# A change to a kernel

A Trainium2 kernel in raw Bass. Each change is traced through the code before it is run; then its result is given, and at the end why.

## The inputs

From the reference program:

~~~python
kernel_name = 'mk_flamingo_gated_d1_seqx_r4_4ac406'
~~~

The reference program's inputs, by name, type and shape:

~~~text
x: float32 [128, 128, 256]
ctx_1024: float32 [128, 128, 256]
fside_Bx16xSxS2_0: float32 [128, 16, 128, 128]
g_xattn: float32 [1]
g_ffn: float32 [1]
L0_xattn_Wq: float32 [256, 256]
L0_xattn_bq: float32 [256]
L0_xattn_Aq: float32 [8, 256]
L0_xattn_Bq: float32 [256, 8]
L0_xattn_Wk: float32 [256, 256]
L0_xattn_bk: float32 [256]
L0_xattn_Ak: float32 [8, 256]
L0_xattn_Bk: float32 [256, 8]
L0_xattn_Wv: float32 [256, 256]
L0_xattn_bv: float32 [256]
L0_xattn_Av: float32 [8, 256]
L0_xattn_Bv: float32 [256, 8]
L0_ffn_Wg: float32 [256, 8]
L0_ffn_bg: float32 [8]
L0_ffn_W1: float32 [8, 256, 256]
L0_ffn_b1: float32 [8, 256]
L0_ffn_W2: float32 [8, 256, 256]
L0_ffn_b2: float32 [8, 256]
~~~

## The kernel

This version passes the check below. Parts that the changes do not touch are left out, as marked.

~~~python
from contextlib import ExitStack
import concourse.bass as bass
from concourse import mybir
F32 = mybir.dt.float32
I32 = mybir.dt.int32
BF16 = mybir.dt.bfloat16
ALU = mybir.AluOpType
ACT = mybir.ActivationFunctionType
AX = mybir.AxisListType
P = 128
N = 128
HID = 256
KC = HID // P
HEADS = 16
# ... lines 15 to 19 left out
TOKENS = N * P
U = 8
FT = 256
HALVES = FT // P
# ... lines 24 to 26 left out
LIST = EXPERTS * TOKENS + TILES * FT
PAIRS = [(0, 0), (0, 1), (0, 2), (1, 0), (1, 1), (2, 0)]
ROWS = D * len(PAIRS)
CELL = 32
# ... lines 31 to 35 left out
class At:
    def __init__(self, i, k, width):
        self.i, self.k, self.width = i, k, width
    def slot(self, m):
        return self.k % m
    def n(self, mul=1, add=0):
        v = self.k * mul + add
        return self.i * (self.width * mul) + v
    def per(self, m, mul=1, add=0):
        v = (self.k // m) * mul + add
        return self.i * (self.width // m * mul) + v
    def minus(self, lag):
        return At(self.i, self.k - lag, self.width)
    def reached(self, least):
        return not isinstance(self.i, int) or self.i * self.width + self.k >= least
# ... lines 51 to 59 left out
def flamingo_block(nc, x, ctx_in, bias, g_xattn, g_ffn, wqT, bq, aq, bqT, wkT, bk, ak, bkT, wvT, bv, av, bvT,
                   wg, bg, w1, w2, b2, consts, row_consts, ids_const, out):
    ctx = ExitStack()
    with ctx:
        def sb(name, shape, dt=F32):
            return ctx.enter_context(nc.sbuf_tensor(name, shape, dt))
        def sem(name):
            return ctx.enter_context(nc.semaphore(name))
        x2_dram = nc.dram_tensor("x2_dram", (TOKENS, HID), F32, kind="Internal").ap()
        list_dram = nc.dram_tensor("list_dram", (LIST, 1), I32, kind="Internal").ap()
# ... lines 70 to 76 stand in the diff
        iota = cst[:, C_IOTA:C_IOTA + 32].rearrange("p (j e) -> p j e", e=EXPERTS)
        ebase = cst[:, C_BASE:C_BASE + 32].rearrange("p (j e) -> p j e", e=EXPERTS)
        W = {w: sb(f"w{w}", [P, KC, HID]) for w in "qkv"}
        A = {w: sb(f"a{w}", [RANK, HID]) for w in "qkv"}
        B = {w: sb(f"b{w}", [RANK, HID]) for w in "qkv"}
        bq_col = sb("bq_col", [P, KC])
        bk_col = sb("bk_col", [P, KC])
        bv_row = sb("bv_row", [1, HID])
# ... lines 85 to 88 left out
        x_sb = sb("x_sb", [P, 8, HID])
        ctx_sb = sb("ctx_sb", [P, 4, HID])
        sc = sb("sc", [P, 4, HEADS * P])
        xn = sb("xn", [P, 2, HID])
        XT = sb("XT", [P, 2, 2 * KC, 2 * P])
        F = {w: sb(f"f{w}", [P, KC * 2 * P]) for w in "qk"}
        REST = {w: sb(f"rest{w}", [P, KC * 2 * P]) for w in "qk"}
        PART = {w: sb(f"part{w}", [P, 3, KC * 2 * P], BF16) for w in "qk"}
        ST = {w: sb(f"st{w}", [ROWS, 2, HEADS, 2 * P], BF16) for w in "qk"}
        V = sb("V", [P, 8, HEADS, CELL])
        PT = sb("PT", [P, 2, HEADS * P])
        OT = sb("OT", [P, HEADS // 4 * P])
        negmax = sb("negmax", [P, 2, HEADS])
        rden = sb("rden", [P, HEADS])
        x2 = sb("x2", [P, 2, HID])
        xn2 = sb("xn2", [P, 2, HID])
        x2T = sb("x2T", [P, 2, KC, P])
        st, mv = sb("st", [P, 2, 6]), sb("mv", [P, 2, 2])
        ve, rs = sb("ve", [P, 2, 1]), sb("rs", [P, 2, 1])
        L = sb("L", [P, 4, EXPERTS])
        lmax, key, pick = sb("lmax", [P, 4]), sb("key", [P, 4, EXPERTS]), sb("pick", [P, 4])
        OH = sb("OH", [P, 4, EXPERTS])
# ... lines 111 to 117 stand in the diff
        zero8 = sb("zero8", [1, EXPERTS])
        end = sb("end", [1, EXPERTS])
        past = sb("past", [1, TILES, EXPERTS])
        ptn = sb("ptn", [1, TILES, EXPERTS])
        e_f, s_f, b_f, ec_f = (sb(t, [1, TILES]) for t in ("e_f", "s_f", "b_f", "ec_f"))
        tile_e = sb("tile_e", [1, TILES], I32)
        tile_b = sb("tile_b", [1, TILES], I32)
        ids = sb("ids", [P, 8, HALVES], I32)
        idc = sb("idc", [P, 4, HALVES], I32)
        old_sc = sc[:].rearrange("p s c -> p (s c)")
        xg = old_sc[:, 0:8 * FT * KC].rearrange("p (s a h) -> p s a h", s=8, a=HALVES)
        w2_sb = old_sc[:, 8 * FT * KC:12 * FT * KC].rearrange("p (s w) -> p s w", s=4)
        xgn = sb("xgn", [P, 2, HALVES, HID])
        xgT = sb("xgT", [P, 2, KC, FT])
        hT = sb("hT", [P, 2, KC, FT])
        w1_sb = sb("w1_sb", [P, 4, KC * HID + KC])
        b2_sb = sb("b2_sb", [1, 4, HID])
        stg, mvg = sb("stg", [P, HALVES, 6]), sb("mvg", [P, HALVES, 2])
        veg, rsg = sb("veg", [P, HALVES]), sb("rsg", [P, HALVES])
        og = sb("og", [P, 2, HALVES, HID])
        bank = [ctx.enter_context(nc.psum_tensor(f"bank{i}", [P, 512], F32)) for i in range(8)]
        b_s, b_t = bank[0:2], bank[2:4]
        b_o, b_x, b_vk, b_q = bank[4], bank[5], bank[6], bank[7]
# ... lines 141 to 143 left out
        s_set = sem("s_set")
        s_list0 = sem("s_list0")
        s_setp, s_setd, s_seta, s_setg = sem("s_setp"), sem("s_setd"), sem("s_seta"), sem("s_setg")
        x_in = [sem(f"x_in{i}") for i in range(8)]
        ctx_inn = [sem(f"ctx_in{i}") for i in range(4)]
        bias_in = [sem(f"bias_in{i}") for i in range(4)]
        st_ok, mv_ok = [sem(f"st_ok{i}") for i in range(2)], [sem(f"mv_ok{i}") for i in range(2)]
        ve_ok, rs_ok, xn_ok, xn2_ok = (sem(t) for t in ("ve_ok", "rs_ok", "xn_ok", "xn2_ok"))
        xt_ready, xt_evac = sem("xt_ready"), sem("xt_evac")
        v_ready, v_evac = sem("v_ready"), sem("v_evac")
        q_ready, q_evac, k_ready, k_evac = sem("q_ready"), sem("q_evac"), sem("k_ready"), sem("k_evac")
        p0_ok, p1_ok, rest_ok, p2_ok = sem("p0_ok"), sem("p1_ok"), sem("rest_ok"), sem("p2_ok")
        qk_in = [sem(f"qk_in{i}") for i in range(2)]
        s_ready, s_used, max_ok, sub_ok = sem("s_ready"), sem("s_used"), sem("max_ok"), sem("sub_ok")
        tr_ready, pt_ready = sem("tr_ready"), sem("pt_ready")
        o_ready, o_used = sem("o_ready"), sem("o_used")
        ot_ready, ot_evac = sem("ot_ready"), sem("ot_evac")
        rden_ok, x2_ok = sem("rden_ok"), sem("x2_ok")
        x2_out = [sem(f"x2_out{i}") for i in range(2)]
        x2t_ready, x2t_evac = sem("x2t_ready"), sem("x2t_evac")
# ... lines 164 to 171 stand in the diff
        w2_in = [sem(f"w2_in{i}") for i in range(4)]
        idc_ok = sem("idc_ok")
        xg_in = [sem(f"xg_in{i}") for i in range(8)]
        stg_ok, mvg_ok, veg_ok, rsg_ok, xgn_ok = (sem(t) for t in ("stg_ok", "mvg_ok", "veg_ok", "rsg_ok", "xgn_ok"))
        gt_ready, gt_evac, h_ready, h_ok, y_ready, og_ok = (
            sem(t) for t in ("gt_ready", "gt_evac", "h_ready", "h_ok", "y_ready", "og_ok"))
        og_out = [sem(f"og_out{i}") for i in range(2)]
        SETUP_DMAS = 20
        x_seq = x.rearrange("(a n) s h -> n s (a h)", a=1)
        ctx_seq = ctx_in.rearrange("(a n) s h -> n s (a h)", a=1)
# ... lines 182 to 189 stand in the diff
        def seq(i, k, lag):
            t = At(i, k - lag, U)
            if isinstance(i, int) and not 0 <= i * U + k - lag < N:
                return None
            return t
        def tile(i, k, lag):
            t = At(i, k - lag, FU)
            if isinstance(i, int) and not 0 <= i * FU + k - lag < TILES:
                return None
            return t
        def norms_at(i, k):
            which = [n for n, lag in enumerate((-5, 2)) if seq(i, k, lag)]
            return (which[0], which[-1] + 1) if which else None
        @block.sync
        def _(sp):
            def load(dst, src):
                sp.dma_start(dst, src).then_inc(s_set, 16)
            load(cst[:], consts)
            load(row[:], row_consts)
            load(ids4[:], ids_const)
            for w, wt, a, b in (("q", wqT, aq, bqT), ("k", wkT, ak, bkT), ("v", wvT, av, bvT)):
                load(W[w][:], wt)
                load(A[w][:], a)
                load(B[w][:], b)
            load(bq_col[:], bq)
# ... lines 215 to 221 left out
            sp.wait_ge(s_setg, 1)
            sp.dma_start(list_dram.rearrange("(p c) o -> p (c o)", p=P), empty[:]).then_inc(s_list0, 16)
            def step(i, k):
                t = seq(i, k, -6)
                if t:
                    if t.reached(4):
                        sp.wait_ge(xt_ready, t.n(1, -3))
                        sp.nop(nofuse=True)
                    sp.dma_start(ctx_sb[:, t.slot(4), :], ctx_seq[t.n()]).then_inc(ctx_inn[t.slot(4)], 16)
                    if t.reached(8):
                        sp.wait_ge(x2_ok, t.n(1, -7))
                        sp.nop(nofuse=True)
                        sp.wait_ge(xn_ok, t.n(1, -7))
                        sp.nop(nofuse=True)
                    sp.dma_start(x_sb[:, t.slot(8), :], x_seq[t.n()]).then_inc(x_in[t.slot(8)], 16)
                t = seq(i, k, -2)
                if t and t.slot(2) == 0:
                    pair = t.k // 2 % 2
                    sp.wait_ge(p2_ok, t.per(2, 2, 2))
                    sp.nop(nofuse=True)
                    if t.reached(4):
                        sp.wait_ge(s_ready, t.n(4, -8))
                    sp.nop(nofuse=True)
                    for w, which in (("q", 0), ("k", 1)):
                        for r, parts in enumerate(PAIRS):
                            sp.dma_start(ST[w][D * r:D * r + D, pair].rearrange("d (h c) t -> d h (c t)", c=KC),
                                         PART[w][:, parts[which], :]).then_inc(qk_in[pair], 16)
                t = seq(i, k, 2)
                if t:
                    sp.wait_ge(x2_ok, t.n(1, 1))
                    sp.nop(nofuse=True)
                    sp.dma_start(x2_seq[t.n()], x2[:, t.slot(2), :]).then_inc(x2_out[t.slot(2)], 16)
                t = seq(i, k, -3)
                if t:
                    if t.reached(4):
                        sp.wait_ge(tr_ready, t.n(4, -12))
                        sp.nop(nofuse=True)
                    for h in range(0, HEADS, 8):
# ... lines 260 to 268 stand in the diff
                if t:
                    if t.reached(8):
                        sp.wait_ge(og_out[t.slot(2)], t.per(2, 16 * HALVES, -48 * HALVES))
                        sp.nop(nofuse=True)
                    b = sp.value_load(tile_b[0:1, bass.ds(t.n(), 1)], min_val=0, max_val=LIST - FT)
                    sp.dma_start(ids[:, t.slot(8), :],
                                 list_dram[bass.ds(b, FT), :].rearrange("(p a) o -> p (a o)", p=P)
                                 ).then_inc(ids_in[t.slot(8)], 16)
                t = tile(i, k, -2)
                if t:
                    if t.reached(4):
                        sp.wait_ge(y_ready, t.n(1, -3))
                        sp.nop(nofuse=True)
                    e = sp.value_load(tile_e[0:1, bass.ds(t.n(), 1)], min_val=0, max_val=EXPERTS - 1)
                    sp.dma_start(w1_sb[:, t.slot(4)], w1[e]).then_inc(w1_in[t.slot(4)], 16)
                    sp.dma_start(w2_sb[:, t.slot(4)], w2[e]).then_inc(w2_in[t.slot(4)], 16)
                    sp.dma_start(b2_sb[:, t.slot(4)], b2[bass.ds(e, 1), :]).then_inc(w2_in[t.slot(4)], 16)
            run_steps(sp, FFIRST, FLAST, FU, FLOOP, fstep)
            for q in og_out:
                sp.wait_ge(q, 16 * HALVES * TILES // 2)
        @block.gpsimd
        def _(pool):
            nc.gpsimd.memset(empty[:], NO_TOKEN).then_inc(s_setg, 1)
            nc.gpsimd.memset(V[:], 1.0).then_inc(s_setg, 1)
            pool.wait_ge(s_setd, 9)
            pool.wait_ge(s_list0, 16)
            def subtract_max(t, h):
                pool.wait_ge(max_ok, t.n(2, h + 1))
# ... lines 297 to 334 stand in the diff
            def fstep(i, k):
                t = tile(i, k, -3)
                if t:
                    pool.wait_ge(idc_ok, t.n(1, 1))
                    if t.reached(8):
                        pool.wait_ge(og_ok, t.n(1, -7))
                    pool.nop(nofuse=True)
                    for a in range(HALVES):
                        nc.gpsimd.indirect_dma_start(
# ... lines 344 to 354 stand in the diff
                    pool.nop(nofuse=True)
                    for a in range(HALVES):
                        nc.gpsimd.indirect_dma_start(
# ... lines 358 to 363 stand in the diff
            mm = nc.tensor.matmul
            pe.wait_ge(s_set, 16 * SETUP_DMAS)
            for n, w in enumerate("qkv"):
                for c in range(KC):
                    ins = mm(bank[n][:, c * HID:(c + 1) * HID], A[w][:, c * P:(c + 1) * P], B[w][:],
                             start=True, stop=True)
            ins.then_inc(s_setp, 1)
            pe.wait_ge(s_setd, 9)
            def scores(t, q):
                pair, tok = t.k // 2 % 2, P * t.slot(2)
                if q == 0 and t.slot(2) == 0:
                    pe.wait_ge(qk_in[pair], t.per(4, 32 * len(PAIRS), 32 * len(PAIRS)))
                if q >= 2 or t.reached(1):
                    pe.wait_ge(s_used, t.n(4, q - 1))
                for h in range(4 * q, 4 * q + 4):
                    col = h % 8 * KC + h // 8
                    ins = mm(b_s[q % 2][:, P * (h % 4):P * (h % 4) + P], ST["q"][:, pair, col, tok:tok + P],
                             ST["k"][:, pair, col, tok:tok + P], start=True, stop=True)
                ins.then_inc(s_ready, 1)
            def turn(t, q):
                if q % 2 == 0:
                    pe.wait_ge(sub_ok, t.n(2, q // 2 + 1))
                if q >= 2 or t.reached(1):
                    pe.wait_ge(pt_ready, t.n(4, q - 1))
                for h in range(4):
                    o = 512 * q + P * h
# ... lines 390 to 396 stand in the diff
                if prev:
                    turn(prev, 0)
                if fin:
                    pe.wait_ge(pt_ready, fin.n(4, 4))
                    if fin.reached(1):
                        pe.wait_ge(ot_evac, fin.n())
                    pe.wait_ge(xt_evac, nxt.n() if nxt else N)
                    for h in range(HEADS):
                        j = h % 4
                        ins = mm(b_x[CELL * j:CELL * j + CELL, P * (h // 4):P * (h // 4) + P],
# ... lines 407 to 416 stand in the diff
                if fin:
                    pe.wait_ge(ot_evac, fin.n(1, 1))
                    for g in range(HEADS // 4):
                        ins = nc.tensor.transpose(b_o[:, P * g:P * g + P], OT[:, P * g:P * g + P], ident)
                if gate:
                    pe.wait_ge(x2t_evac, gate.n(1, 1))
                    for c in range(KC):
                        ins = mm(log_ps, x2T[:, gate.slot(2), c, :], wg_sb[:, c, :],
                                 start=(c == 0), stop=(c == KC - 1))
                grp = seq(i, k, 5)
                if grp and grp.slot(4) == 3:
                    pe.wait_ge(cnt_ok, grp.per(4, 4, 4))
                    mm(pos_ps, tri, OH[:], start=True, stop=False)
                    ins = mm(pos_ps, ones, CNT[:, 0:4, :], start=False, stop=True)
                if ins:
                    ins.then_inc(o_ready, 1)
                if nxt:
                    pe.wait_ge(xn_ok, nxt.n(1, 1))
                    pe.wait_ge(ctx_inn[nxt.slot(4)], nxt.per(4, 16, 16))
                    if nxt.reached(1):
                        pe.wait_ge(xt_evac, nxt.n())
                    if fin:
                        pe.wait_ge(ot_evac, fin.n(1, 1))
                    for c in range(KC):
                        nc.tensor.transpose(b_x[:, c * P:c * P + P],
                                            xn[:, nxt.slot(2), c * P:c * P + P], ident)
                    for c in range(KC):
                        ins = nc.tensor.transpose(b_x[:, (KC + c) * P:(KC + c) * P + P],
                                                  ctx_sb[:, nxt.slot(4), c * P:c * P + P], ident)
                    ins.then_inc(xt_ready, 1)
                if cur:
# ... lines 448 to 462 stand in the diff
                    if nxt.reached(1):
                        pe.wait_ge(v_evac, nxt.n())
                    if nxt.reached(2):
                        pe.wait_ge(k_evac, nxt.per(2))
                    mm(b_vk[:, 0:HID], ones[0:1, :], bv_row[:], start=True, stop=False)
                    for c in range(KC):
                        ins = mm(b_vk[:, 0:HID], XT[:, pair, KC + c, tok:tok + P], W["v"][:, c, :],
                                 start=False, stop=(c == KC - 1))
                    ins.then_inc(v_ready, 1)
                if cur:
                    scores(cur, 3)
                if prev:
                    turn(prev, 3)
                if nxt and nxt.slot(2) == 1:
                    if nxt.reached(2):
                        pe.wait_ge(q_evac, nxt.per(2))
                    if old:
                        pe.wait_ge(x2t_evac, old.n(1, 1))
                    for o in range(KC):
                        for c in range(KC):
# ... lines 483 to 494 stand in the diff
            def fstep(i, k):
                t = tile(i, k, 0)
                if t:
                    pe.wait_ge(gt_evac, t.n(1, 1))
                    pe.wait_ge(w1_in[t.slot(4)], t.per(4, 16, 16))
                    if t.reached(2):
                        pe.wait_ge(h_ok, t.n(1, -1))
                    for o in range(KC):
                        for c in range(KC):
                            ins = mm(bank[2 + t.slot(2)][:, FT * o:FT * o + FT],
                                     w1_sb[:, t.slot(4), c * HID + o * P:c * HID + o * P + P],
                                     xgT[:, t.slot(2), c, :], start=(c == 0), stop=(c == KC - 1))
                    ins.then_inc(h_ready, 1)
                t = tile(i, k, 1)
                if t:
                    pe.wait_ge(h_ok, t.n(1, 1))
                    pe.wait_ge(w2_in[t.slot(4)], t.per(4, 32, 32))
                    if t.reached(2):
                        pe.wait_ge(og_ok, t.n(1, -1))
                    for a in range(HALVES):
                        y_half = bank[6 + t.slot(2)][:, HID * a:HID * a + HID]
                        mm(y_half, ones[0:1, :], b2_sb[:, t.slot(4), :], start=True, stop=False)
                        for c in range(KC):
                            ins = mm(y_half, hT[:, t.slot(2), c, a * P:a * P + P],
                                     w2_sb[:, t.slot(4), c * HID:c * HID + HID], start=False, stop=(c == KC - 1))
                    ins.then_inc(y_ready, 1)
                t = tile(i, k, -1)
                if t:
                    pe.wait_ge(xgn_ok, t.n(HALVES, HALVES))
                    if t.reached(2):
                        pe.wait_ge(gt_evac, t.n(1, -1))
                    for c in range(KC):
                        for a in range(HALVES):
                            o = c * FT + a * P
                            ins = nc.tensor.transpose(bank[t.slot(2)][:, o:o + P],
                                                      xgn[:, t.slot(2), a, c * P:c * P + P], ident)
                    ins.then_inc(gt_ready, 1)
            run_steps(pe, FFIRST, FLAST, FU, FLOOP, fstep)
        @block.scalar
        def _(act):
            act.wait_ge(s_set, 16 * SETUP_DMAS)
# ... lines 536 to 558 stand in the diff
                    if nxt.reached(4):
# ... lines 560 to 577 stand in the diff
                        act.wait_ge(ot_ready, nxt.n(1, -7))
# ... lines 579 to 600 stand in the diff
                if t:
                    act.wait_ge(h_ready, t.n(1, 1))
                    if t.reached(2):
                        act.wait_ge(y_ready, t.n(1, -1))
                    for o in range(KC):
                        ins = nc.scalar.activation(hT[:, t.slot(2), o, :],
                                                   bank[2 + t.slot(2)][:, FT * o:FT * o + FT], ACT.Gelu,
                                                   bias=w1_sb[:, t.slot(4), KC * HID + o:KC * HID + o + 1])
                    ins.then_inc(h_ok, 1)
                t = tile(i, k, -1)
                if t:
                    act.wait_ge(gt_ready, t.n(1, 1))
                    if t.reached(2):
                        act.wait_ge(h_ready, t.n(1, -1))
                    nc.scalar.copy(xgT[:, t.slot(2)], bank[t.slot(2)][:].rearrange("p (c t) -> p c t", t=FT)
# ... lines 616 to 618 left out
        def _(dve):
# ... lines 620 to 622 left out
            for n, w in enumerate("qkv"):
                nc.vector.scalar_tensor_tensor(out=W[w][:], in0=bank[n][:].rearrange("p (c h) -> p c h", c=KC),
                                               scalar=LORA, in1=W[w][:], op0=ALU.mult, op1=ALU.add).then_inc(s_setd, 1)
# ... lines 626 to 628 left out
            nc.vector.tensor_scalar(W["q"][:], W["q"][:], D ** -0.5, None, ALU.mult).then_inc(s_setd, 1)
            nc.vector.tensor_scalar(bq_col[:], bq_col[:], D ** -0.5, None, ALU.mult).then_inc(s_setd, 1)
            nc.vector.tensor_scalar(W["v"][:], W["v"][:], tg[:, 0:1], None, ALU.mult).then_inc(s_setd, 1)
            nc.vector.tensor_scalar(bv_row[:], bv_row[:], tg[0:1, 0:1], None, ALU.mult).then_inc(s_setd, 1)
            dve.wait_ge(s_setd, 9)
            def row_apply(src, dst, mv, rs, rs_s, done, at, free=None):
                dve.wait_ge(rs_s, at)
                if free:
                    dve.wait_ge(*free)
                nc.vector.tensor_scalar(dst, src, mv[:, 0:1], rs, ALU.subtract, ALU.mult).then_inc(done, 1)
            def add_bias(t, q):
                if q == 0:
                    dve.wait_ge(bias_in[t.slot(4)], t.per(4, 32, 32))
# ... lines 642 to 652 left out
            def step(i, k):
                cur, done, gate, ahead = seq(i, k, 0), seq(i, k, 2), seq(i, k, 4), seq(i, k, -5)
                here = At(i, k, U)
                if cur:
                    add_bias(cur, 0)
                    add_bias(cur, 1)
                    row_max(cur, 0)
                if here.reached(2) and (gate or done or seq(i, k, 5)):
                    dve.wait_ge(o_ready, here.n(1, -1))
                    if gate:
                        if gate.slot(4) == 0 and gate.reached(4):
                            dve.wait_ge(oh_ok, gate.per(4))
                        ins = nc.vector.tensor_tensor(L[:, gate.slot(4), :], log_ps, bg_all[:], ALU.add)
                        ins.then_inc(l_ok, 1)
                    grp = seq(i, k, 5)
                    if grp and grp.slot(4) == 3:
                        g = grp.per(4, 1, 1)
                        if grp.reached(7):
                            dve.wait_ge(ids4_next, grp.per(4))
                        ins = nc.vector.tensor_tensor(where[:], pos_ps, ebase, ALU.add)
                        ins.then_inc(pos_ok, 1)
                        dve.wait_ge(pos_ok, g)
                        nc.vector.tensor_tensor(where[:], where[:], OH[:], ALU.mult).then_inc(where_ok, 1)
# ... lines 676 to 685 stand in the diff
                        nc.vector.reciprocal(rden[:], o_ps[:, :, D]).then_inc(rden_ok, 1)
                        dve.wait_ge(rden_ok, done.n(1, 1))
                        if done.reached(2):
                            dve.wait_ge(x2_out[done.slot(2)], done.per(2, 16))
                        y = x2[:, done.slot(2), :]
                        nc.vector.tensor_tensor(y.rearrange("p (h d) -> p h d", d=D), o_ps[:, :, 0:D],
                                                rden[:].unsqueeze(2).broadcast_to([P, HEADS, D]),
                                                ALU.mult).then_inc(o_used, 1)
                        dve.wait_ge(o_used, here.n(1, -1))
                        nc.vector.tensor_tensor(y, y, x_sb[:, done.slot(8), :], ALU.add).then_inc(x2_ok, 1)
                    else:
                        if gate:
                            dve.wait_ge(l_ok, gate.n(1, 1))
                        dve.sem_inc(o_used, 1)
                norms = []
                if ahead:
                    norms.append((0, ahead, x_sb[:, ahead.slot(8), :]))
                    dve.wait_ge(x_in[ahead.slot(8)], ahead.per(8, 16, 16))
# ... lines 704 to 726 left out
                if gate and gate.slot(4) == 3:
                    g = gate.per(4, 1, 1)
                    dve.wait_ge(l_ok, gate.n(1, 1))
# ... lines 730 to 744 left out
                    for j in range(4):
                        nc.vector.tensor_tensor(CNT[:, j + 1, :], CNT[:, j, :], OH[:, j, :], ALU.add).then_inc(cnt_ok, 1)
                        dve.wait_ge(cnt_ok, gate.per(4, 4, j + 1))
            run_steps(dve, FIRST, LAST, U, LOOP, step)
            made = [0]
            def link(ins):
                made[0] += 1
                ins.then_inc(s_tab, 1)
                dve.wait_ge(s_tab, made[0])
            M = TOKENS // FT
            dve.wait_ge(c_ready, 1)
            link(nc.vector.tensor_copy(cnt[:], b_o[0:1, 0:EXPERTS]))
            link(nc.vector.tensor_tensor(over[:], cnt[:].unsqueeze(2).broadcast_to([1, EXPERTS, M]),
# ... lines 758 to 760 left out
            link(nc.vector.tensor_tensor(past[:], row[:, R_J:R_J256].rearrange("p (j e) -> p j e", e=EXPERTS),
                                         end[:].unsqueeze(1).broadcast_to([1, TILES, EXPERTS]), ALU.is_ge))
            link(nc.vector.tensor_tensor(ptn[:], past[:], nt[:].unsqueeze(1).broadcast_to([1, TILES, EXPERTS]),
                                         ALU.mult))
            link(nc.vector.tensor_reduce(e_f[:], past[:], AX.X, ALU.add))
            link(nc.vector.tensor_reduce(s_f[:], ptn[:], AX.X, ALU.add))
            link(nc.vector.scalar_tensor_tensor(out=b_f[:], in0=s_f[:], scalar=float(-FT), in1=row[:, R_J256:R_END],
                                                op0=ALU.mult, op1=ALU.add))
            link(nc.vector.scalar_tensor_tensor(out=b_f[:], in0=e_f[:], scalar=float(TOKENS), in1=b_f[:],
                                                op0=ALU.mult, op1=ALU.add))
            link(nc.vector.tensor_scalar(ec_f[:], e_f[:], float(EXPERTS - 1), None, ALU.min))
# ... lines 772 to 790 stand in the diff
                    if t.reached(2):
                        dve.wait_ge(og_out[t.slot(2)], t.per(2, 16 * HALVES))
                    nc.vector.scalar_tensor_tensor(out=og[:, t.slot(2)].rearrange("p a h -> p (a h)"),
# ... lines 794 to 799 stand in the diff
                    for a in range(HALVES):
                        nc.vector.bn_stats(stg[:, a, :], xg[:, t.slot(8), a, :]).then_inc(stg_ok, 1)
                    for a in range(HALVES):
                        dve.wait_ge(stg_ok, t.n(HALVES, a + 1))
                        dve.nop(nofuse=True)
# ... lines 805 to 810 stand in the diff
    import concourse.bacc as bacc
    from concourse.bass_utils import run_bass_kernel_spmd
    a = {k: np.ascontiguousarray(v) for k, v in inputs.items()}
    def chunks(m):
        return np.ascontiguousarray(m.reshape(KC, P, -1).transpose(1, 0, 2))
    arrays = {
        "x": a["x"], "ctx_in": a["ctx_1024"], "bias": a["fside_Bx16xSxS2_0"],
        "g_xattn": a["g_xattn"].reshape(1), "g_ffn": a["g_ffn"].reshape(1),
    }
    def heads_inside(m):
        return np.ascontiguousarray(m.reshape(-1, KC, 8, D).transpose(0, 1, 3, 2).reshape(-1, HID))
    for w in "qkv":
# ... lines 823 to 825 left out
        b = b.reshape(1, HID) if w == "v" else b
# ... lines 827 to 830 left out
    w1 = np.stack([chunks(m).reshape(P, KC * HID) for m in a["L0_ffn_W1"]])
    b1 = a["L0_ffn_b1"].reshape(EXPERTS, KC, P).transpose(0, 2, 1)
    arrays["w1"] = np.ascontiguousarray(np.concatenate([w1, b1], axis=2))
    arrays["w2"] = np.stack([chunks(m).reshape(P, KC * HID) for m in a["L0_ffn_W2"]])
# ... lines 835 to 857 left out
~~~

## The check

Each version is built for the chip and then run in the instruction-level simulator with its race detector on. The run must end, and the outputs must be finite and agree with the reference within bounds. A version can fail by a data race, a semaphore race, a deadlock, NaN or inf, wrong values, a read of memory that it has not written, or a refusal by the build. The simulator fills memory that was never written with NaN and refuses most reads of bytes that still belong to an earlier tile. The race detector takes semaphore waits and drains, with what follows from them, as order. Queue order serves between TensorE's matmuls and transposes, except in the row-tile case below; on another engine it does not order a compute instruction's write after an earlier compute instruction's read, whatever the distance. It also counts as data races, when nothing orders them, two engines on one PSUM bank and 32-partition quadrant, reads included; two matmuls from different row tiles of one tiling mode into one bank and quadrant; and two Pool instructions in which different Q7 cores both read or both write the same 16 partitions, the cores being counted from each operand's start partition. A wait on an engine's compute instruction covers its earlier compute instructions. Most reads of SBUF or PSUM bytes last written under another tensor's name are refused, padding included.

## Change 1, to the kernel above

~~~diff
--- before.py
+++ after.py
@@ -70,7 +70,7 @@
         cst = sb("cst", [P, C_END])
         row = sb("row", [1, R_END])
         ids4 = sb("ids4", [P, 4])
-        ids4_i = sb("ids4_i", [P, 4], I32)
+        ids4_i = sb("ids4_i", [P, 2, 4], I32)
         empty = sb("empty", [P, LIST // P], I32)
         ident, tri, ones = cst[:, C_ID:C_ID + P], cst[:, C_TRI:C_TRI + P], cst[:, C_ONE:C_ONE + P]
         minus_half = cst[:, C_HALF:C_HALF + 1]
@@ -111,7 +111,7 @@
         CNT = sb("CNT", [P, 5, EXPERTS])
         where = sb("where", [P, 4, EXPERTS])
         slot_f = sb("slot_f", [P, 4])
-        slot_i = sb("slot_i", [P, 4], I32)
+        slot_i = sb("slot_i", [P, 2, 4], I32)
         cnt = sb("cnt", [1, EXPERTS])
         over = sb("over", [1, EXPERTS, TOKENS // FT])
         nt = sb("nt", [1, EXPERTS])
@@ -164,8 +164,8 @@
         l_ok, lmax_ok, lt_ok, key_ok, pick_ok, oh_ok, cnt0_ok, cnt_ok = (
             sem(t) for t in ("l_ok", "lmax_ok", "lt_ok", "key_ok", "pick_ok", "oh_ok", "cnt0_ok", "cnt_ok"))
         ids4_ok, ids4_next = sem("ids4_ok"), sem("ids4_next")
-        pos_ok, where_ok, slotf_ok, slot_ok, ids_out = (
-            sem(t) for t in ("pos_ok", "where_ok", "slotf_ok", "slot_ok", "ids_out"))
+        pos_ok, where_ok, slotf_ok, slot_ok = (sem(t) for t in ("pos_ok", "where_ok", "slotf_ok", "slot_ok"))
+        ids_out = [sem(f"ids_out{i}") for i in range(2)]
         c_ready, s_tab, tab_ok = sem("c_ready"), sem("s_tab"), sem("tab_ok")
         ids_in = [sem(f"ids_in{i}") for i in range(8)]
         w1_in = [sem(f"w1_in{i}") for i in range(4)]
@@ -182,8 +182,8 @@
         bias_seq = bias.rearrange("n h q k -> n q h k")
         x2_seq = x2_dram.rearrange("(n s) h -> n s h", s=P)
         out_rows = out.rearrange("n s h -> (n s) h")
-        LOOP = (1, N // U - 1)
-        FIRST, LAST = -6, N + 5
+        LOOP = (2, N // U - 1)
+        FIRST, LAST = -6, N + 8
         FLOOP = (1, TILES // FU - 1)
         FFIRST, FLAST = -5, TILES + 1
         block = ctx.enter_context(nc.Block())
@@ -260,9 +260,8 @@
                         sp.dma_start(sc[:, t.slot(4), h * P:(h + 8) * P].rearrange("p (h k) -> p h k", h=8),
                                      bias_seq[t.n(), :, h:h + 8, :]).then_inc(bias_in[t.slot(4)], 16)
             run_steps(sp, FIRST, LAST, U, LOOP, step)
-            for q in x2_out:
+            for q in x2_out + ids_out:
                 sp.wait_ge(q, 16 * (N // 2))
-            sp.wait_ge(ids_out, 16 * N)
             sp.wait_ge(tab_ok, 1)
             def fstep(i, k):
                 t = tile(i, k, -5)
@@ -297,38 +296,46 @@
                 s = sc[:, t.slot(4), 1024 * h:1024 * h + 1024].rearrange("p (h k) -> p h k", h=8)
                 m = negmax[:, t.slot(2), 8 * h:8 * h + 8].unsqueeze(2).broadcast_to([P, 8, P])
                 nc.gpsimd.tensor_tensor(s, s, m, ALU.add).then_inc(sub_ok, 1)
+            def rest(t, n):
+                w = "qk"[n]
+                pool.wait_ge(p0_ok, t.per(2, 2, n + 1))
+                if t.reached(2):
+                    pool.wait_ge(p2_ok, t.per(2, 2, n - 1))
+                nc.gpsimd.tensor_tensor(REST[w][:], F[w][:], PART[w][:, 0, :], ALU.subtract).then_inc(rest_ok, 1)
+            def last_part(t, n):
+                w = "qk"[n]
+                pool.wait_ge(p1_ok, t.per(2, 2, n + 1))
+                nc.gpsimd.tensor_tensor(PART[w][:, 2, :], REST[w][:], PART[w][:, 1, :],
+                                        ALU.subtract).then_inc(p2_ok, 1)
             def step(i, k):
                 cur, late = seq(i, k, 0), seq(i, k, -2)
-                if late and late.slot(2) == 0:
-                    for n, w in enumerate("qk"):
-                        pool.wait_ge(p0_ok, late.per(2, 2, n + 1))
-                        if late.reached(2):
-                            pool.wait_ge(p2_ok, late.per(2, 2))
-                        nc.gpsimd.tensor_tensor(REST[w][:], F[w][:], PART[w][:, 0, :],
-                                                ALU.subtract).then_inc(rest_ok, 1)
+                split = late and late.slot(2) == 0
+                if split:
+                    rest(late, 0)
                 if cur:
                     subtract_max(cur, 0)
+                if split:
+                    rest(late, 1)
                 norms = norms_at(i, k)
                 if norms:
                     a, b = norms
                     pool.wait_ge(ve_ok, At(i, k, U).n(1, 6))
                     nc.gpsimd.tensor_tensor(rs[:, a:b, 0], ve[:, a:b, 0], minus_half.broadcast_to([P, b - a]),
                                             ALU.pow).then_inc(rs_ok, 1)
-                if late and late.slot(2) == 0:
-                    for n, w in enumerate("qk"):
-                        pool.wait_ge(p1_ok, late.per(2, 2, n + 1))
-                        nc.gpsimd.tensor_tensor(PART[w][:, 2, :], REST[w][:], PART[w][:, 1, :],
-                                                ALU.subtract).then_inc(p2_ok, 1)
+                if split:
+                    last_part(late, 0)
                 if cur:
                     subtract_max(cur, 1)
-                t = seq(i, k, 6)
-                if t and t.slot(4) == 3:
+                if split:
+                    last_part(late, 1)
+                t = seq(i, k, 9)
+                if t:
                     pool.wait_ge(slot_ok, t.per(4, 1, 1))
                     pool.nop(nofuse=True)
-                    for j in range(4):
-                        nc.gpsimd.indirect_dma_start(
-                            list_dram, bass.IndirectOffsetOnAxis(ap=slot_i[:, j:j + 1], axis=0),
-                            ids4_i[:, j:j + 1], None).then_inc(ids_out, 16)
+                    g, j = t.k // 4 % 2, t.slot(4)
+                    nc.gpsimd.indirect_dma_start(
+                        list_dram, bass.IndirectOffsetOnAxis(ap=slot_i[:, g, j:j + 1], axis=0),
+                        ids4_i[:, g, j:j + 1], None).then_inc(ids_out[g], 16)
             run_steps(pool, FIRST, LAST, U, LOOP, step)
             for q in x2_out:
                 pool.wait_ge(q, 16 * (N // 2))
@@ -344,11 +351,6 @@
                             xg[:, t.slot(8), a, :], None, x2_dram,
                             bass.IndirectOffsetOnAxis(ap=idc[:, t.slot(4), a:a + 1], axis=0)
                         ).then_inc(xg_in[t.slot(8)], 16)
-                t = tile(i, k, -2)
-                if t:
-                    pool.wait_ge(veg_ok, t.n(1, 1))
-                    nc.gpsimd.tensor_tensor(rsg[:], veg[:], minus_half.broadcast_to([P, HALVES]),
-                                            ALU.pow).then_inc(rsg_ok, 1)
                 t = tile(i, k, 2)
                 if t:
                     pool.wait_ge(og_ok, t.n(1, 1))
@@ -358,6 +360,11 @@
                             out_rows, bass.IndirectOffsetOnAxis(ap=ids[:, t.slot(8), a:a + 1], axis=0),
                             og[:, t.slot(2), a, :], None, bounds_check=TOKENS - 1, oob_is_err=False
                         ).then_inc(og_out[t.slot(2)], 16)
+                t = tile(i, k, -2)
+                if t:
+                    pool.wait_ge(veg_ok, t.n(1, 1))
+                    nc.gpsimd.tensor_tensor(rsg[:], veg[:], minus_half.broadcast_to([P, HALVES]),
+                                            ALU.pow).then_inc(rsg_ok, 1)
             run_steps(pool, FFIRST, FLAST, FU, FLOOP, fstep)
         @block.tensor
         def _(pe):
@@ -390,7 +397,7 @@
                     ins = nc.tensor.transpose(b_t[q % 2][:, P * h:P * h + P], sc[:, t.slot(4), o:o + P], ident)
                 ins.then_inc(tr_ready, 1)
             def step(i, k):
-                nxt, cur, prev, fin, old, gate = (seq(i, k, lag) for lag in (-4, 0, 1, 2, 3, 4))
+                nxt, late, cur, prev, fin, old, gate = (seq(i, k, lag) for lag in (-4, -2, 0, 1, 2, 3, 4))
                 here = At(i, k, U)
                 if cur:
                     scores(cur, 0)
@@ -407,10 +414,27 @@
                                  V[:, fin.slot(8), h, :], PT[:, fin.slot(2), P * h:P * h + P],
                                  start=True, stop=True, tile_position=(0, CELL * j))
                     ins.then_inc(ot_ready, 1)
+                if late and late.slot(2) == 0:
+                    pair = late.k // 2 % 2
+                    pe.wait_ge(v_evac, late.n(1, 2))
+                    for o in range(KC):
+                        for c in range(KC):
+                            ins = mm(b_vk[:, 256 * o:256 * o + 256], W["k"][:, c, o * P:o * P + P],
+                                     XT[:, pair, KC + c, :], start=(c == 0), stop=(c == KC - 1))
+                    ins.then_inc(k_ready, 1)
                 if cur:
                     scores(cur, 1)
                 if prev:
                     turn(prev, 1)
+                if old:
+                    pe.wait_ge(xn2_ok, old.n(1, 1))
+                    if old.reached(1):
+                        pe.wait_ge(x2t_evac, old.n())
+                    pe.wait_ge(q_evac, nxt.per(2) if nxt else N // 2)
+                    for c in range(KC):
+                        ins = nc.tensor.transpose(b_q[:, c * P:c * P + P],
+                                                  xn2[:, old.slot(2), c * P:c * P + P], ident)
+                    ins.then_inc(x2t_ready, 1)
                 ins = None
                 if here.reached(3):
                     pe.wait_ge(o_used, here.n(1, -2))
@@ -448,15 +472,6 @@
                     scores(cur, 2)
                 if prev:
                     turn(prev, 2)
-                if old:
-                    pe.wait_ge(xn2_ok, old.n(1, 1))
-                    if old.reached(1):
-                        pe.wait_ge(x2t_evac, old.n())
-                    pe.wait_ge(q_evac, nxt.per(2) if nxt else N // 2)
-                    for c in range(KC):
-                        ins = nc.tensor.transpose(b_q[:, c * P:c * P + P],
-                                                  xn2[:, old.slot(2), c * P:c * P + P], ident)
-                    ins.then_inc(x2t_ready, 1)
                 if nxt:
                     pair, tok = nxt.k // 2 % 2, P * nxt.slot(2)
                     pe.wait_ge(xt_evac, nxt.n(1, 1))
@@ -483,12 +498,6 @@
                             ins = mm(b_q[:, 256 * o:256 * o + 256], W["q"][:, c, o * P:o * P + P],
                                      XT[:, pair, c, :], start=(c == 0), stop=(c == KC - 1))
                     ins.then_inc(q_ready, 1)
-                    pe.wait_ge(v_evac, nxt.n(1, 1))
-                    for o in range(KC):
-                        for c in range(KC):
-                            ins = mm(b_vk[:, 256 * o:256 * o + 256], W["k"][:, c, o * P:o * P + P],
-                                     XT[:, pair, KC + c, :], start=(c == 0), stop=(c == KC - 1))
-                    ins.then_inc(k_ready, 1)
             run_steps(pe, FIRST, LAST, U, LOOP, step)
             pe.wait_ge(o_used, N + 3)
             mm(b_o[:, 0:EXPERTS], ones, CNT[:, 4, :], start=True, stop=True).then_inc(c_ready, 1)
@@ -536,23 +545,49 @@
             nc.scalar.activation(tg[:], g_raw[:], ACT.Tanh).then_inc(s_seta, 1)
             act.wait_ge(s_setd, 9)
             act.wait_ge(s_setg, 2)
+            def project(t, n):
+                w, ps, ready, evac, col = (("q", b_q, q_ready, q_evac, bq_col),
+                                           ("k", b_vk, k_ready, k_evac, bk_col))[n]
+                act.wait_ge(ready, t.per(2, 1, 1))
+                if t.reached(2):
+                    act.wait_ge(rest_ok, t.per(2, 2, n - 1))
+                    act.wait_ge(qk_in[(t.k // 2 + 1) % 2], t.minus(2).per(4, 32 * len(PAIRS), 32 * len(PAIRS)))
+                for o in range(KC):
+                    ins = nc.scalar.activation(F[w][:, 256 * o:256 * o + 256], ps[:, 256 * o:256 * o + 256],
+                                               ACT.Identity, bias=col[:, o:o + 1])
+                ins.then_inc(evac, 1)
+                act.wait_ge(evac, t.per(2, 1, 1))
+                nc.scalar.copy(PART[w][:, 0, :], F[w][:]).then_inc(p0_ok, 1)
+            def second_part(t, n):
+                w = "qk"[n]
+                act.wait_ge(rest_ok, t.per(2, 2, n + 1))
+                nc.scalar.copy(PART[w][:, 1, :], REST[w][:]).then_inc(p1_ok, 1)
+            def probs(t, q):
+                act.wait_ge(tr_ready, t.n(4, q + 1))
+                if q == 0 and t.reached(2):
+                    act.wait_ge(ot_ready, t.n(1, -1))
+                nc.scalar.activation(PT[:, t.slot(2), 512 * q:512 * q + 512], b_t[q % 2][:],
+                                     ACT.Exp).then_inc(pt_ready, 1)
             def step(i, k):
                 nxt, late, prev, fin, old = (seq(i, k, lag) for lag in (-4, -2, 1, 2, 3))
-                def probs(q):
-                    act.wait_ge(tr_ready, prev.n(4, q + 1))
-                    if q == 0 and prev.reached(2):
-                        act.wait_ge(ot_ready, prev.n(1, -1))
-                    nc.scalar.activation(PT[:, prev.slot(2), 512 * q:512 * q + 512], b_t[q % 2][:],
-                                         ACT.Exp).then_inc(pt_ready, 1)
+                split = late and late.slot(2) == 0
                 if prev:
-                    probs(0)
+                    probs(prev, 0)
                 if fin:
                     act.wait_ge(ot_ready, fin.n(1, 1))
                     if fin.reached(1):
                         act.wait_ge(o_ready, fin.n())
                     nc.scalar.copy(OT[:], b_x[:]).then_inc(ot_evac, 1)
+                if split:
+                    project(late, 1)
                 if prev:
-                    probs(1)
+                    probs(prev, 1)
+                if old:
+                    act.wait_ge(x2t_ready, old.n(1, 1))
+                    if old.reached(2):
+                        act.wait_ge(o_ready, old.n())
+                    nc.scalar.copy(x2T[:, old.slot(2)], b_q[:, 0:HID].rearrange("p (c t) -> p c t", t=P)
+                                   ).then_inc(x2t_evac, 1)
                 if nxt:
                     pair, tok = nxt.k // 2 % 2, P * nxt.slot(2)
                     act.wait_ge(xt_ready, nxt.n(1, 1))
@@ -560,18 +595,12 @@
                         act.wait_ge(k_ready, nxt.per(2, 1, -1))
                     nc.scalar.copy(XT[:, pair, :, tok:tok + P],
                                    b_x[:].rearrange("p (c t) -> p c t", t=P)).then_inc(xt_evac, 1)
-                if late and late.slot(2) == 0:
-                    for n, w in enumerate("qk"):
-                        act.wait_ge(rest_ok, late.per(2, 2, n + 1))
-                        nc.scalar.copy(PART[w][:, 1, :], REST[w][:]).then_inc(p1_ok, 1)
+                if split:
+                    second_part(late, 0)
                 if prev:
-                    probs(2)
-                if old:
-                    act.wait_ge(x2t_ready, old.n(1, 1))
-                    if old.reached(2):
-                        act.wait_ge(o_ready, old.n(1, 1))
-                    nc.scalar.copy(x2T[:, old.slot(2)], b_q[:, 0:HID].rearrange("p (c t) -> p c t", t=P)
-                                   ).then_inc(x2t_evac, 1)
+                    probs(prev, 2)
+                if split:
+                    second_part(late, 1)
                 if nxt:
                     act.wait_ge(v_ready, nxt.n(1, 1))
                     if nxt.reached(8):
@@ -579,22 +608,9 @@
                     nc.scalar.copy(V[:, nxt.slot(8), :, 0:D],
                                    b_vk[:, 0:HID].rearrange("p (h d) -> p h d", d=D)).then_inc(v_evac, 1)
                 if prev:
-                    probs(3)
+                    probs(prev, 3)
                 if nxt and nxt.slot(2) == 1:
-                    for n, (w, ps, ready, evac, col) in enumerate((("q", b_q, q_ready, q_evac, bq_col),
-                                                                   ("k", b_vk, k_ready, k_evac, bk_col))):
-                        act.wait_ge(ready, nxt.per(2, 1, 1))
-                        if nxt.reached(2):
-                            act.wait_ge(rest_ok, nxt.per(2, 2))
-                            act.wait_ge(qk_in[(nxt.k // 2 + 1) % 2],
-                                        nxt.minus(2).per(4, 32 * len(PAIRS), 32 * len(PAIRS)))
-                        for o in range(KC):
-                            ins = nc.scalar.activation(F[w][:, 256 * o:256 * o + 256],
-                                                       ps[:, 256 * o:256 * o + 256],
-                                                       ACT.Identity, bias=col[:, o:o + 1])
-                        ins.then_inc(evac, 1)
-                        act.wait_ge(evac, nxt.per(2, 1, 1))
-                        nc.scalar.copy(PART[w][:, 0, :], F[w][:]).then_inc(p0_ok, 1)
+                    project(nxt.minus(1), 0)
             run_steps(act, FIRST, LAST, U, LOOP, step)
             def fstep(i, k):
                 t = tile(i, k, 0)
@@ -676,10 +692,10 @@
                         dve.wait_ge(where_ok, g)
                         nc.vector.tensor_reduce(slot_f[:], where[:], AX.X, ALU.add).then_inc(slotf_ok, 1)
                         dve.wait_ge(slotf_ok, g)
-                        if grp.reached(7):
-                            dve.wait_ge(ids_out, grp.per(4, 64))
-                        nc.vector.tensor_copy(ids4_i[:], ids4[:]).then_inc(ids4_ok, 1)
-                        nc.vector.tensor_copy(slot_i[:], slot_f[:]).then_inc(slot_ok, 1)
+                        if grp.reached(11):
+                            dve.wait_ge(ids_out[grp.k // 4 % 2], grp.per(8, 64))
+                        nc.vector.tensor_copy(ids4_i[:, grp.k // 4 % 2, :], ids4[:]).then_inc(ids4_ok, 1)
+                        nc.vector.tensor_copy(slot_i[:, grp.k // 4 % 2, :], slot_f[:]).then_inc(slot_ok, 1)
                         dve.wait_ge(ids4_ok, g)
                         nc.vector.tensor_scalar(ids4[:], ids4[:], float(4 * P), None, ALU.add).then_inc(ids4_next, 1)
                     if done:
@@ -772,19 +788,6 @@
             link(nc.vector.tensor_copy(tile_e[:], ec_f[:]))
             nc.vector.tensor_copy(tile_b[:], b_f[:]).then_inc(tab_ok, 1)
             def fstep(i, k):
-                t = tile(i, k, -4)
-                if t:
-                    dve.wait_ge(ids_in[t.slot(8)], t.per(8, 16, 16))
-                    if t.reached(4):
-                        dve.wait_ge(xg_in[(t.k + 4) % 8], t.minus(4).per(8, 32, 32))
-                    nc.vector.tensor_scalar(idc[:, t.slot(4), :], ids[:, t.slot(8), :], float(TOKENS - 1), None,
-                                            ALU.min).then_inc(idc_ok, 1)
-                t = tile(i, k, -1)
-                if t:
-                    for a in range(HALVES):
-                        row_apply(xg[:, t.slot(8), a, :], xgn[:, t.slot(2), a, :], mvg[:, a, :], rsg[:, a:a + 1],
-                                  rsg_ok, xgn_ok, t.n(1, 1),
-                                  (gt_ready, t.n(1, -1)) if a == 0 and t.reached(2) else None)
                 t = tile(i, k, 2)
                 if t:
                     dve.wait_ge(y_ready, t.n(1, 1))
@@ -794,6 +797,12 @@
                                                    in0=bank[6 + t.slot(2)][:], scalar=tg[:, 1:2],
                                                    in1=xg[:, t.slot(8)].rearrange("p a h -> p (a h)"),
                                                    op0=ALU.mult, op1=ALU.add).then_inc(og_ok, 1)
+                t = tile(i, k, -1)
+                if t:
+                    for a in range(HALVES):
+                        row_apply(xg[:, t.slot(8), a, :], xgn[:, t.slot(2), a, :], mvg[:, a, :], rsg[:, a:a + 1],
+                                  rsg_ok, xgn_ok, t.n(1, 1),
+                                  (gt_ready, t.n(1, -1)) if a == 0 and t.reached(2) else None)
                 t = tile(i, k, -2)
                 if t:
                     dve.wait_ge(xg_in[t.slot(8)], t.per(8, 32, 32))
@@ -805,6 +814,13 @@
                         nc.vector.bn_aggr(mvg[:, a, :], stg[:, a, :]).then_inc(mvg_ok, 1)
                     dve.wait_ge(mvg_ok, t.n(HALVES, HALVES))
                     nc.vector.tensor_scalar(veg[:], mvg[:, :, 1], EPS, None, ALU.add).then_inc(veg_ok, 1)
+                t = tile(i, k, -4)
+                if t:
+                    dve.wait_ge(ids_in[t.slot(8)], t.per(8, 16, 16))
+                    if t.reached(4):
+                        dve.wait_ge(xg_in[(t.k + 4) % 8], t.minus(4).per(8, 32, 32))
+                    nc.vector.tensor_scalar(idc[:, t.slot(4), :], ids[:, t.slot(8), :], float(TOKENS - 1), None,
+                                            ALU.min).then_inc(idc_ok, 1)
             run_steps(dve, FFIRST, FLAST, FU, FLOOP, fstep)
 def kernel(**inputs):
     import numpy as np
~~~

### Trace

1. Hunks in order.
 - `ids4_i`, `slot_i` become `[P, 2, 4]`.
 - `ids_out` becomes two semaphores.
 - `LOOP` becomes `(2, N // U - 1)`; `LAST` goes from `N + 5` to `N + 8`.
 - SP's final wait covers `x2_out + ids_out`.
 - Pool: `rest`/`last_part` are interleaved with `subtract_max`; the scatter goes from a burst of four at lag 6 to one per step at lag 9. In `fstep` the rsg power moves behind the output scatter.
 - PE: the k projection (bank 6, `b_vk`) moves from lag -4 to `late`; the x2 transposes (bank 7, `b_q`) move earlier.
 - ACT: `project`, `second_part` and `probs` are hoisted; the k projection is evacuated at `late`; the `x2T` copy is earlier, with its `o_ready` wait lowered by one.
 - DVE: slot buffers are indexed by `grp.k // 4 % 2`, guarded by `ids_out[g]`; the `fstep` blocks are reordered.

2. Scatter buffers. Group G (sequences 4G..4G+3) is computed by DVE at step 4G+8 and scattered at steps 4G+9..4G+12. DVE rewrites half G%2 for group G+2 at step 4G+16. The wait for G=2 has grp=11: `per(8, 64)` = 64, which is the four DMAs of group 0. G=3: 15//8*64 = 64, group 1. G=4: 19//8*64 = 128, groups 0 and 2. Each semaphore carries only its own half. Pool waits `slot_ok` at G+1, and that copy follows the `ids4_i` copy on DVE, so both are covered. The total per semaphore is 16 groups * 64 = 1024 = `16 * (N // 2)`. These bytes are ordered.

3. Loop bounds. At lag 9, loop trip i=1, k=0 would be sequence -1, hence the start at 2: 16-9 = 7. The last scatter, t=127, is at step 136 = N+8. `run_steps` is left out, but before the change the last scatter group was at 127+6 = 133 = `N + 5`, and SP waited for all `16 * N`. LAST must therefore be inclusive, and every engine now runs steps 134, 135 and 136.

4. What does each engine do unconditionally in those three steps? PE has, outside every `if fin` or `if gate`, `if here.reached(3): pe.wait_ge(o_used, here.n(1, -2))`. At step s it asks for s-2. The increments are DVE's, inside `if here.reached(2) and (gate or done or seq(i, k, 5))`: one from `.then_inc(o_used, 1)` if `done`, else `dve.sem_inc(o_used, 1)`. The first is at step 2. The last step where the condition holds is seq lag 5 with t=127, step 132. Steps 2..132 give 131 increments.
 - Step 3: PE asks 1, given by step 2.
 - Step 64: PE asks 62; DVE has given 62 after step 63.
 - Step 133 (the old last one): PE asks 131 = N+3, just available. The following `pe.wait_ge(o_used, N + 3)` agrees with this total.
 - Step 134 (new): PE asks 132. At step 134 DVE has gate=130, done=132, lag 5 = 129, all None, so it increments nothing.

5. Could a later increment release it? DVE's own check `dve.wait_ge(o_used, here.n(1, -1))` in the `done` branch fixes one increment per step from step 2, so hidden lines cannot be adding more during the main part. The printed DVE tail after `run_steps` goes to `dve.wait_ge(c_ready, 1)`. `c_ready` is raised by PE only after its own `run_steps`. PE stands at step 134 for 132, while DVE stands for `c_ready`; SP waits for `tab_ok`, which DVE gives later. The cycle is closed, on every schedule.

6. Is a race met before that? The k projection: pair p at step 2p-2 waits `v_evac` at 2p+2, so v(2p+1) has left bank 6. v(2p+2), later in that step, waits `k_evac` at p+1. ACT's XT write of t=4 waits `k_ready` >= 1, and the q matmuls of pair 0 come earlier on PE, so both reads are covered.

7. F, PART and REST. `project(t, n)` waits `rest_ok` at 2p+n-1. The order of rests is q0, k0, q1, k1, so this is q's or k's previous rest: q asks 2p-1, k asks 2p. The DMA of pair p-1 is waited through `qk_in[(p+1)%2]` at its full count. `rest` waits `p2_ok` 2p+n-1, the previous `last_part` of the same w, which itself followed ACT's read of REST through `p1_ok`. Nothing is open.

8. The lowered wait on `x2T`: step s, old=s-3, slot last read by the gate matmul at step s-1, whose `o_ready` count is s-2 = old+1; the new wait asks only old. Is the read unordered? ACT also waits `x2t_ready` at old+1, raised by PE transposes issued after the gate matmul of step s-1. A wait on an engine's compute instruction covers its earlier compute instructions, and the Trainium skill's TensorE page has matmuls complete in program order. The gap is filled. The `b_q` transposes wait `q_evac`, and the q matmuls wait `x2t_evac` at old+1.

9. In-step cycles: Pool's `rest(late, 1)` needs ACT's `project(late, 1)`, which needs PE's k projection, behind only `turn(prev, 0)` and fin work whose `sub_ok` and `pt_ready` come from the step before or from `probs(prev, 0..3)` of it. No cycle. `fstep`: DVE reads `mvg`/`rsg` at lag -1 before rewriting at lag -2, and Pool's rsg then follows `veg_ok`. `idc` for lag -4 is used by Pool at lag -3, next step. These hold.

10. Weighing: buffers and parities hold up, and no race shows in the moved code. The lengthened tail does not: `LAST = N + 8` makes PE ask `o_used` >= 132 at step 134, while only 131 increments are ever made. That is certain, and the forecast is a hang near the end of the first phase.

Verdict before the run: it deadlocks (chance of passing: 4 in 100).

### Result

The version deadlocked.

~~~text
DeadlockException: Deadlock detected!
simulate(): machine quiescent with 24 timeline(s) still parked — deadlock:
  core 0 I-2593: parked on SemWait { wait: SyncWait { sync_type: semaphore, id: 195, ant_name: Some("idc_ok"), wait_mode: sem_ge_imm, wait_value: Some(1), wait_reg: None }, receive_overhead_ns: 8 }
  core 0 I-6303: parked on SemWait { wait: SyncWait { sync_type: semaphore, id: 151, ant_name: Some("o_used"), wait_mode: sem_ge_imm, wait_value: Some(132), wait_reg: None }, receive_overhead_ns: 12 }
  core 0 I-7958: parked on SemWait { wait: SyncWait { sync_type: semaphore, id: 209, ant_name: Some("gt_ready"), wait_mode: sem_ge_imm, wait_value: Some(1), wait_reg: None }, receive_overhead_ns: 8 }
  core 0 I-949: parked on SemWait { wait: SyncWait { sync_type: semaphore, id: 178, ant_name: Some("tab_ok"), wait_mode: sem_ge_imm, wait_value: Some(1), wait_reg: None }, receive_overhead_ns: 0 }
  core 0 I-9901: parked on SemWait { wait: SyncWait { sync_type: semaphore, id: 176, ant_name: Some("c_ready"), wait_mode: sem_ge_imm, wait_value: Some(1), wait_reg: None }, receive_overhead_ns: 7 }
[cut]
~~~

## Trying a fix

Steps 4 and 5 of the trace found it: "o_used" parked at 132 is PE's unguarded wait at step 134, which `LAST = N + 8` added; "c_ready" is DVE's and "tab_ok" SP's. The repair must limit PE's wait to steps with `b_o` work, where DVE's increments suffice.

~~~diff
--- before.py
+++ after.py
@@ -437,5 +437,5 @@
                     ins.then_inc(x2t_ready, 1)
                 ins = None
-                if here.reached(3):
+                if here.reached(3) and (fin or gate or seq(i, k, 5)):
                     pe.wait_ge(o_used, here.n(1, -2))
                 if fin:
~~~

PE's last wait in the steps is now at step 132, for 130. Steps 133 to 136 write nothing to `b_o`, and the wait for `N + 3` = 131 after them still precedes the count matmul. The other printed waits of the added steps are guarded. The remaining risk is a fault in the second phase, whose reordered blocks the first run never reached; their `mvg`, `rsg` and `idc` reuse recounts as ordered. Chance of passing: 88 in 100.

The patched version passed the check.

The pass confirms that the guard removes the deadlock and that the reordered second phase runs clean; the patched version was not run on a chip. The patch cures the fault. In steps 133 to 136 no tensor work touches `b_o`, and the later wait for `N + 3` keeps the count matmul ordered. Nothing of the change is given up, and the printed lines show no second place to mend.

## Why change 1 failed

A wait for more than the total of all increments never passes. The rule comes from the code's arithmetic, which the message confirms. Before the change the same unguarded line was protected only by the range ending at step 133, where the demand equals the total exactly. A chip would hang too, since the Trainium skill's "Debugging Trainium Hangs" page lists an unsatisfiable semaphore wait as a usual cause.

The trace in hindsight. The trace's forecast was right, by the right cause. Step 4 decided it.

Step 5 leaves part of its ground unsaid. `wait_ge` is only a lower bound, so extra increments would also pass it. In the `done` branch they would let it pass before the multiply that writes `y` had ended, and the kernel before the change passed with the race detector on. The steps after the last `done` still lean on left-out lines; the parked wait shows that the total stayed short.

Step 9 is false in "behind only `turn(prev, 0)` and fin work": `scores(cur, 0)` also stands in front, waiting on `qk_in` and `s_used`. That no cycle arises there rested partly on left-out vector lines; the patched version, which ran to its end, bears it out.

Step 8 holds: the lowered `o_ready` wait on `x2T` stands in the patched version, which passed with the race detector on.

To carry over. When a later pipeline lag extends a step range shared by all engines, look for waits outside the per-item guards and compare their value in each added step with the total number of increments the other engine makes.
